# A change to a kernel

A Trainium2 kernel in Tile. Each change is traced through the code before it is run; then its result is given, and at the end why.

## The inputs

From the reference program:

~~~python
kernel_name = 'mk_conv_seq_d2_conv_nchw192_45ec43'
~~~

The reference program's inputs, by name, type and shape:

~~~text
x: float32 [8, 192, 64, 64]
L0_conv_W_in: float32 [384, 192]
L0_conv_W_dw: float32 [384, 1, 3, 3]
L0_conv_b_dw: float32 [384]
L0_conv_W_xd: float32 [16, 384]
L0_conv_W_w: float32 [4608, 16]
L0_conv_W_l: float32 [1536, 16]
L0_conv_W_u: float32 [1536, 16]
L0_conv_W_d: float32 [1536, 16]
L0_conv_w_m: float32 [4]
L0_conv_grn_gamma: float32 [384]
L0_conv_grn_beta: float32 [384]
L0_conv_ln_w: float32 [384]
L0_conv_ln_b: float32 [384]
L0_conv_W_out: float32 [192, 384]
L1_conv_norm1_g: float32 [192]
L1_conv_norm1_b: float32 [192]
L1_conv_qkv_w: float32 [576, 192]
L1_conv_qkv_b: float32 [576]
L1_conv_proj_w: float32 [192, 192]
L1_conv_proj_b: float32 [192]
L1_conv_rpb_table: float32 [225, 6]
L1_conv_temperature: float32 [6, 1, 1]
L1_conv_norm2_g: float32 [192]
L1_conv_norm2_b: float32 [192]
L1_conv_fc1_w: float32 [768, 192]
L1_conv_fc1_b: float32 [768]
L1_conv_fc2_w: float32 [192, 768]
L1_conv_fc2_b: float32 [192]
~~~

## The kernel

This version passes the check below. Parts that the changes do not touch are left out, as marked.

~~~python
import heapq
from contextlib import ExitStack
import numpy as np
import concourse.bass as bass
import concourse.tile as tile
from concourse import mybir
from concourse._compat import with_exitstack
from concourse.masks import make_identity
F32 = mybir.dt.float32
U8 = mybir.dt.uint8
AF = mybir.ActivationFunctionType
ALU = mybir.AluOpType
AX = mybir.AxisListType
PSUM = bass.MemoryType.PSUM
DRAM = bass.MemoryType.DRAM
P = 128
B, DM, H, W = 8, 192, 64, 64
DIN, ND, NS = 384, 4, 16
CT = DIN // P
CH = 8
HEADS, HD, WS = 6, 32, 8
HALF = DM // 2
NG = H // WS
GT = WS * W
NT = GT // P
FF = 4 * DM
NM = FF // P
NR = 3 * NT * 2
RG = 32
NEG = -100.0
LN_EXP = "natural_log_exp_and_others"
def view(ap, dims, offset=0):
    return bass.AP(ap.tensor, ap.offset + offset, [ap.ap[0]] + dims)
class Held:
    def __init__(self, pool, shape, name, bufs=None, tag=None, dtype=F32):
        self.args = pool, shape, dtype, name, tag or name, bufs or pool.bufs
        self.tag, self.bufs = (id(pool), tag or name), bufs or pool.bufs
        self.users, self.left, self.end, self.tile = [], 0, 0.0, None
    def make(self):
        pool, shape, dtype, name, tag, bufs = self.args
        self.tile = pool.tile(shape, dtype, name=name, tag=tag, bufs=bufs)
    def __call__(self):
        return self.tile
class Step:
    def __init__(self, engine, fn, cost, rank, lane, n):
        self.engine, self.fn, self.cost, self.rank, self.lane, self.n = engine, fn, cost, rank, lane, n
        self.before, self.after, self.makes, self.held = 0, [], [], []
        self.ready = self.start = self.end = 0.0
class Plan:
    HOP = 70.0
    TICK, ENTRY = 10240 / 3, 3060.0
    SLACK = 100.0
    def __init__(self):
        self.steps, self.writers, self.readers = [], {}, {}
        self.parts = {}
        self.rank, self.lane = 0.0, 0
# ... lines 57 to 90 left out
        s.before = len(deps)
# ... lines 92 to 94 left out
    def _index(self, items):
        for item in items:
            h = item[0] if isinstance(item, tuple) else item
            self.parts.setdefault(h, set()).add(item)
    def _overlaps(self, item, table):
        h = item[0] if isinstance(item, tuple) else item
        for k in self.parts.get(h, ()):
            if k in table and (k == item or not isinstance(k, tuple) or not isinstance(item, tuple)):
                yield k
# ... lines 104 to 107 left out
        def clock(k):
            if k not in full:
                full[k] = counted.get(k - 1, 0.0) >= self.ENTRY
            return 2.4 if full[k] else 1.2
        def stream(t, cycles, share):
            while cycles > 1e-6:
                k = int(t / self.TICK)
                rate = clock(k)
                m = min(cycles, ((k + 1) * self.TICK - t) * rate + 1e-3)
                counted[k] = counted.get(k, 0.0) + m * share
                cycles -= m
                t += m / rate
            return t
# ... lines 121 to 125 left out
        def startable(s):
            t, need = s.ready, {}
            for h in s.makes:
                q = queues[h.tag, s.lane]
                if q[first[h.tag, s.lane]] is not s:
                    return None
                need[h.tag] = need.get(h.tag, 0) + 1
            for tag, n in need.items():
                if len(slots[tag]) < n:
                    return None
                t = max(t, sorted(slots[tag])[n - 1])
            return t
# ... lines 138 to 196 left out
def tile_ss2d_then_window_attention(ctx: ExitStack, tc: tile.TileContext, a: dict, out: bass.AP):
    nc = tc.nc
    x = a["x"]
    const = ctx.enter_context(tc.tile_pool(name="const", bufs=1))
    queues = [nc.sync, nc.scalar]
    n_loads = 0
    def load(name, src=None, rows=None):
        nonlocal n_loads
        src = a[name] if src is None else src
        shape = list(src.shape)
        t = const.tile([rows or shape[0]] + shape[1:], F32, tag=name, name=name)
        if rows:
            nc.vector.memset(t[HALF:rows], 0.0)
        queues[n_loads % 2].dma_start(t[0 : shape[0]], src)
        n_loads += 1
        return t
    def blank(name, shape, value=None):
        t = const.tile(shape, F32, tag=name, name=name)
        if value is not None:
            nc.vector.memset(t, value)
        return t
    w_in = load("w_in", rows=P)
    vecs = load("vecs")
    w_xd = load("w_xd")
    w_g1 = load("w_g1")
    w_g2 = load("w_g2")
    w_m = load("w_m", a["w_m"].partition_broadcast(P))
    w_out = load("w_out")
    w_qk = load("w_qk", rows=P)
    w_v = load("w_v", rows=P)
    b_v = load("b_v")
    w_pr = load("w_pr", rows=P)
    n1_g = load("n1_g", a["n1_g"].partition_broadcast(P))
    n_cols = load("n_cols")
    temp = load("temp", a["temp"].partition_broadcast(P))
    rpb = load("rpb")
    w_f1 = load("w_f1", rows=P)
    w_f2 = load("w_f2")
    b_f2 = load("b_f2")
    b_dw, gamma, beta, ln_w, ln_b = (vecs[:, k, :] for k in range(5))
    n1_b, n2_g, n2_b = (n_cols[:, k, :] for k in range(3))
    ident = blank("ident", [P, P])
    make_identity(nc, ident)
    ones = blank("ones", [P, P], 1.0)
    mean384 = blank("mean384", [P, P], 1.0 / DIN)
    eps5 = blank("eps5", [P, 1], 1e-5)
    eps7 = blank("eps7", [P, 1], 1e-7)
    neg = blank("neg", [P, 64], NEG)
    hid = [[blank(f"hid{d}_{ct}", [P, (H + 2) * CH], 0.0) for ct in range(CT)] for d in range(ND)]
    xin = [blank(f"xin{k}", [P, WS, W + 2], 0.0) for k in range(2)]
    w_cv = blank("w_cv", [P, CT, 4, 3, RG], 0.0)
    strip = blank("strip", [P, 4, 4 * (W + 2)], 0.0)
    xt = blank("xt", [P, 2, 8, W], 0.0)
    sT, oT, xT = (blank(n, [P, 2, GT], 0.0) for n in ("sT", "oT", "xT"))
    for t in (sT, oT, xT):
        nc.vector.memset(t[HALF : HALF + 1, 1, :], 1.0)
    dram = ctx.enter_context(tc.tile_pool(name="dram", bufs=2, space=DRAM))
    pad = [dram.tile([DIN, H + 2, W + 2], F32, name=f"pad{k}", bufs=1) for k in range(2)]
    for k in range(2):
        for row in (0, H + 1):
            nc.sync.dma_start(
                pad[k][:, row, :].rearrange("(n p) w -> p n w", p=P), hid[0][0][:, 0 : CT * (W + 2)].rearrange("p (n w) -> p n w", n=CT)
            )
    with tc.tile_pool(name="prep", bufs=2) as prep, tc.tile_pool(name="prep_ps", bufs=2, space=PSUM) as prep_ps:
        w_dw = prep.tile([3 * RG, CT * 4 * 3], F32, name="w_dw")
        nc.sync.dma_start(w_dw, a["w_dw"])
        id3 = prep.tile([3 * RG, RG], F32, name="id3")
        nc.vector.tensor_add(id3, ident[0 : 3 * RG, 0:RG], ident[0 : 3 * RG, RG : 2 * RG])
        nc.vector.tensor_add(id3, id3, ident[0 : 3 * RG, 2 * RG : 3 * RG])
        nc.vector.tensor_mul(
# ... lines 267 to 273 left out
        wsum = prep.tile([P, CT], F32, name="wsum")
        nc.vector.tensor_reduce(wsum, w_out, AX.X, ALU.add, negate=True)
        nc.vector.tensor_scalar(wsum, wsum, 1.0 / DM, None, ALU.mult)
        for ct in range(CT):
            nc.vector.tensor_scalar(w_out[:, ct, :], w_out[:, ct, :], wsum[:, ct : ct + 1], None, ALU.add)
        def bias_row(name, dst, products, *more):
            n = dst.shape[-1]
            row = prep.tile([1, n], F32, name="row_" + name)
            nc.sync.dma_start(row, a[name])
            for at in range(0, n, 384):
                m = min(384, n - at)
                ps = prep_ps.tile([P, 512], F32, name="ps_pre")
                for k, (lhsT, rhs) in enumerate(products):
                    nc.tensor.matmul(
                        ps[0:1, 0:m], lhsT=lhsT, rhs=rhs[:, at : at + m], start=k == 0, stop=k == len(products) - 1
                    )
                nc.vector.tensor_add(row[:, at : at + m], row[:, at : at + m], ps[0:1, 0:m])
            for extra in more:
                got = prep.tile([1, n], F32, name="more_" + name)
                nc.sync.dma_start(got, a[extra])
                nc.vector.tensor_add(row, row, got)
            nc.sync.dma_start(dst[HALF : HALF + 1, 1, :], row)
        bias_row("b_qk", w_qk, [(n1_b[:, ci : ci + 1], w_qk[0:HALF, ci, :]) for ci in range(2)])
        for j in range(2):
            ps = prep_ps.tile([P, 512], F32, name="ps_pre")
            for ci in range(2):
                nc.tensor.matmul(
                    ps[0:HALF, 0:1],
                    lhsT=w_v[0:HALF, ci, j * HALF : (j + 1) * HALF],
                    rhs=n1_b[:, ci : ci + 1],
                    start=ci == 0,
                    stop=ci == 1,
                )
            nc.vector.tensor_add(b_v[:, j : j + 1], b_v[:, j : j + 1], ps[0:HALF, 0:1])
        bias_row("b_pr", w_pr, [(b_v[:, j : j + 1], w_pr[0:HALF, j, :]) for j in range(2)], "n1_br")
        bias_row("b_f1", w_f1, [(n2_b[:, ci : ci + 1], w_f1[0:HALF, ci, :]) for ci in range(2)])
        for ci in range(2):
            w = w_f1[0:HALF, ci, :]
            nc.vector.tensor_scalar(w, w, n2_g[:, ci : ci + 1], None, ALU.mult)
        top_b = prep.tile([P, 3], F32, name="top_b")
        nc.vector.tensor_reduce(top_b, rpb, AX.X, ALU.max)
        nc.vector.tensor_sub(rpb, rpb, top_b.unsqueeze(2).to_broadcast([P, 3, 64]))
    spool = ctx.enter_context(tc.tile_pool(name="scan", bufs=2))
    fpool = ctx.enter_context(tc.tile_pool(name="front", bufs=1))
    lpool = ctx.enter_context(tc.tile_pool(name="rows", bufs=3))
    small = ctx.enter_context(tc.tile_pool(name="small", bufs=2))
    g_ps = ctx.enter_context(tc.tile_pool(name="g_ps", bufs=1, space=PSUM))
    n_ps = ctx.enter_context(tc.tile_pool(name="n_ps", bufs=2, space=PSUM))
    u_ps = ctx.enter_context(tc.tile_pool(name="u_ps", bufs=2, space=PSUM))
    l_ps = ctx.enter_context(tc.tile_pool(name="l_ps", bufs=2, space=PSUM))
    nc.scalar.preload_act_table_set(LN_EXP)
    plan = Plan()
# ... lines 326 to 328 left out
    mm = lambda slots, n, share=1.0: (slots * n * 4.0, share)
    dma = lambda n=1: (350.0 * n, 2600.0)
    tiny = (150.0, 90.0)
    def bank(name="lp"):
        return Held(l_ps, [P, 512], name, tag="lp")
    def rsqrt(v, key, shape, name, gain=1.0):
        r = Held(small, shape, name + "_r")
        plan("ACT", tiny, lambda: nc.scalar.activation(r(), v(), AF.Ln), r=[key], w=[r])
        plan("ACT", tiny, lambda: nc.scalar.activation(r(), r(), AF.Exp, scale=-0.5), w=[r])
        def newton():
            nc.gpsimd.tensor_mul(v(), v(), r())
            nc.gpsimd.tensor_mul(v(), v(), r())
            nc.gpsimd.tensor_scalar(v(), v(), -0.5 * gain, 1.5 * gain, ALU.mult, ALU.add)
            nc.gpsimd.tensor_mul(v(), v(), r())
        plan("POOL", (900.0, 60.0), newton, r=[r], w=[key])
    def front(b, xs, xsT):
        xb = x[b].rearrange("(k p) h w -> p k h w", p=HALF)
        padded = pad[b % 2]
        def project(ct, s):
# ... lines 348 to 355 left out
            pin = bank()
            def products():
                out = pin().rearrange("p (h w) -> p h w", h=8)
                for k in range(2):
                    nc.tensor.matmul(
                        out, lhsT=w_in[:, k, ct * P : (ct + 1) * P], rhs=xt[:, k], start=k == 0, stop=k == 1
                    )
# ... lines 363 to 370 left out
            plan(
                "SP",
                dma(),
                lambda: nc.sync.dma_start(own[:, 8 * s + 1 : 8 * s + 9, :], cur),
                r=[("xin", s % 2)],
                w=[("pad", b % 2, ct, s)],
            )
        def convolve(ct, s):
            own = padded[ct * P : (ct + 1) * P]
            pc = bank()
            rows4 = strip.rearrange("p q (h w) -> p q h w", h=4)
            for k in range(2):
                def read(row=8 * s + 4 * k):
                    for dy in range(3):
                        nc.sync.dma_start(
                            strip[dy * RG : (dy + 1) * RG],
                            own[:, row + dy : row + dy + 4, :].rearrange("(q m) h w -> m q (h w)", m=RG),
                        )
                near = [("pad", b % 2, ct, n) for n in range(max(0, s + k - 1), min(NG, s + k + 1))]
                plan("SP", dma(3), read, r=near, w=["strip"])
                def products(k=k):
                    for dx in range(3):
                        for q in range(4):
                            nc.tensor.matmul(
                                pc()[q * RG : (q + 1) * RG, k * 256 : (k + 1) * 256].rearrange("p (h w) -> p h w", h=4),
                                lhsT=w_cv[:, ct, q, dx, :],
                                rhs=rows4[:, q, :, dx : dx + W],
                                start=dx == 0,
                                stop=dx == 2,
                            )
                plan("PE", mm(3, 256), products, r=["strip"], w=[(pc, k)])
            rows = slice(s * 64, (s + 1) * 64)
            st = Held(fpool, [P, CH, 64], "st")
            plan(
                "ACT",
                (650.0, 150.0),
                lambda: nc.scalar.activation(
                    st().rearrange("p t (i c) -> p i c t", c=CH),
                    pc().rearrange("p (i c t) -> p i c t", c=CH, t=CH),
                    AF.Identity,
                    bias=b_dw[:, ct : ct + 1],
                ),
                r=[pc],
                w=[st],
            )
            sn = Held(fpool, [P, 8, W], "sn")
            plan(
                "ACT",
                act(512),
                lambda: nc.scalar.activation(
                    sn(), pc().rearrange("p (h w) -> p h w", h=8), AF.Identity, bias=b_dw[:, ct : ct + 1]
                ),
                r=[pc],
                w=[sn],
            )
            plan("SP", dma(), lambda: nc.sync.dma_start(xs()[:, ct, :, rows], st()), r=[st], w=[(xs, ct, s)])
            plan("SP", dma(), lambda: nc.sync.dma_start(xsT()[:, ct, :, rows], sn()), r=[sn], w=[(xsT, ct, s)])
        for ct in range(CT):
            for s in range(NG + 1):
# ... lines 430 to 433 left out
                yield
    def scan(b, xs, xsT, z, made):
        gx = Held(small, [P, CT, CH], "gx")
        def by(ap, d):
            return ap.rearrange("p (i c) -> p i c", c=CH) if d % 2 == 0 else ap.rearrange("p (c i) -> p c i", c=CH)
        def state(d, ct, row=1):
            s = hid[d][ct]
            return view(s, [[1, 512]], row * CH) if d % 2 == 0 else view(s, [[H + 2, CH], [1, H]], row)
        def like(ap, d):
            return ap if d % 2 == 0 else by(ap, d)
        def proxy(t):
            x0 = Held(spool, [P, CT, 512], "x0", bufs=1)
            plan("SP", dma(), lambda: nc.sync.dma_start(x0(), xs()[:, :, t, :]), r=[xs], w=[x0])
            px = bank()
            def products():
                for ct in range(CT):
                    nc.tensor.matmul(px(), lhsT=w_xd[:, ct, :], rhs=x0()[:, ct, :], start=ct == 0, stop=ct == CT - 1)
# ... lines 451 to 462 left out
            return x0, xe, xo
        def project(dst, w, row, n, col, xp):
            rows = slice(row, row + n)
            nc.tensor.matmul(dst, lhsT=w[rows, col : col + P], rhs=xp[rows, :], start=True, stop=True)
        def tile_of(t, d, ct, xp, x0, y3, last):
# ... lines 468 to 482 left out
            def xv():
                v = by(flat(), d)
                return v[:, :, ::-1] if d == 2 else v[:, ::-1, :] if d == 3 else v
# ... lines 486 to 489 left out
                def start():
                    now = by(view(hid[d][ct], [[1, 512]], CH), d) if d % 2 == 0 else state(d, ct)
                    nc.vector.tensor_mul(now, by(pl(), d), xv())
                plan("DVE", vec(512), start, r=[pl, xd], w=[h_key])
            else:
                g = Held(g_ps, [P, 2, 512], "g")
                nb = Held(n_ps, [P, 512], "nb")
                def gates():
                    project(pl(), w_g1, 96, RG, ch, xp())
                    for r in range(2):
                        project(g()[:, r, :], w_g1, RG * r, RG, ch, xp())
                    project(nb(), w_g1, 64, RG, ch, xp())
# ... lines 502 to 508 left out
                plan("ACT", act(1024), lambda: nc.scalar.activation(ab(), g(), AF.Abs), r=[g], w=[ab])
                def by_state(dst, src, row, n):
                    if d % 2 == 0:
                        nc.vector.tensor_mul(dst, src, view(hid[d][ct], [[CH, n], [1, 512]], row * CH))
                    else:
                        nc.vector.tensor_mul(
                            dst.rearrange("p r (c i) -> p r c i", c=CH),
                            src.rearrange("p r (c i) -> p r c i", c=CH),
                            view(hid[d][ct], [[1, n], [H + 2, CH], [1, H]], row),
                        )
# ... lines 519 to 572 left out
                def both():
                    project(pd(), w_g2, 0, 64, ch, xp())
                    project(pu(), w_g2, 64, 64, ch, xp())
# ... lines 576 to 592 left out
                def onto():
                    y = by(yt(), 0)
                    if d == 2:
                        nc.gpsimd.tensor_add(y, y, by(dx(), 0))
                    else:
                        nc.gpsimd.tensor_add(y, y, dx().rearrange("p (c i) -> p i c", c=CH))
# ... lines 599 to 602 left out
            def means():
                for ct in range(CT):
                    nc.tensor.matmul(pm(), lhsT=mean384, rhs=y3()[:, ct, :], start=ct == 0, stop=ct == CT - 1)
# ... lines 606 to 616 left out
            def variances():
                for tt in range(NT):
                    for ct in range(CT):
                        nc.tensor.matmul(
                            pv()[:, tt : tt + 1],
                            lhsT=sq()[:, ct, tt * P : (tt + 1) * P],
                            rhs=mean384[:, 0:1],
                            start=ct == 0,
                            stop=ct == CT - 1,
                        )
# ... lines 627 to 693 left out
        def total():
            nc.vector.tensor_reduce(gn(), gx(), AX.X, ALU.add)
            nc.vector.tensor_scalar(gn(), gn(), 1e-18, None, ALU.max)
            nc.vector.tensor_copy(gr(), gn())
# ... lines 698 to 701 left out
        def mean_g():
            for ct in range(CT):
                nc.tensor.matmul(
                    pg()[:, 0:1], lhsT=mean384, rhs=gn()[:, ct : ct + 1], start=ct == 0, stop=ct == CT - 1
                )
        plan("PE", mm(3, 128), mean_g, r=[gn], w=[pg])
        sc, bb, rd = Held(small, [P, CT], "sc"), Held(small, [P, CT], "bb"), Held(small, [P, 1], "rd")
        wz = Held(small, [P, CT, DM], "wz")
        def weights():
            nc.vector.tensor_scalar(rd(), pg()[:, 0:1], 1e-6, None, ALU.add)
            nc.vector.reciprocal(rd(), rd())
            nc.vector.tensor_scalar(sc(), gn(), rd(), None, ALU.mult)
            nc.vector.tensor_mul(sc(), sc(), gamma)
            nc.vector.tensor_scalar(sc(), sc(), 1.0, None, ALU.add)
            nc.vector.tensor_mul(bb(), sc(), ln_b)
            nc.vector.tensor_add(bb(), bb(), beta)
            nc.vector.tensor_mul(sc(), sc(), ln_w)
            for ct in range(CT):
                nc.vector.tensor_scalar(wz()[:, ct, :], w_out[:, ct, :], sc()[:, ct : ct + 1], None, ALU.mult)
        plan("DVE", (2000.0, 80.0), weights, r=[pg, gn], w=[rd, sc, bb, wz])
        pb = bank()
        def bias():
            for ct in range(CT):
                nc.tensor.matmul(
                    pb()[0:1, 0:DM], lhsT=bb()[:, ct : ct + 1], rhs=w_out[:, ct, :], start=ct == 0, stop=ct == CT - 1
                )
        plan("PE", mm(3, DM), bias, r=[bb], w=[pb])
        bz = Held(small, [1, DM], "bz")
        plan("ACT", act(DM), lambda: nc.scalar.copy(bz(), pb()[0:1, 0:DM]), r=[pb], w=[bz])
        made[b] = wz, bz
        yield
    def window_row(b, g, z, wz, bz):
        def two_blocks(dst, key, src):
            for ci in range(2):
                pt = bank()
                def turn(ci=ci, pt=pt):
                    for tt in range(NT):
                        nc.tensor.transpose(
                            pt()[0:HALF, tt * P : (tt + 1) * P], src()[:, tt, ci * HALF : (ci + 1) * HALF], ident
                        )
                plan("PE", mm(4, P, 0.75), turn, r=[src], w=[pt])
                plan(
                    "ACT",
                    act(512),
                    lambda ci=ci, pt=pt: nc.scalar.copy(dst[0:HALF, ci, :], pt()[0:HALF, :]),
                    r=[pt],
                    w=[(key, ci)],
                )
        zg = Held(lpool, [P, CT, CH, 64], "six", bufs=2)
        plan("SP", dma(), lambda: nc.sync.dma_start(zg(), z()[:, :, :, g * 64 : (g + 1) * 64]), r=[z], w=[zg])
        s0 = Held(lpool, [P, NT, DM], "s0", bufs=2)
        junk = Held(lpool, [P, DM], "junk", bufs=1)
        for t2 in range(2):
            pz = bank()
            ss = Held(small, [P, 2], "ss")
            for k in range(2):
                def tokens(t2=t2, k=k, pz=pz):
                    tt = 2 * t2 + k
                    for ct in range(CT + 1):
                        for w in range(2):
                            half = pz()[64 * w : 64 * w + 64, k * DM : (k + 1) * DM]
                            if ct < CT:
                                tok = view(zg(), [[CH, 64]], ct * 512 + 2 * tt + w)
                                nc.tensor.matmul(half, lhsT=tok, rhs=wz()[:, ct, :], start=ct == 0, stop=False)
                            else:
                                nc.tensor.matmul(half, lhsT=ones[0:1, 0:64], rhs=bz(), start=False, stop=True)
                plan("PE", mm(4, DM, 0.8), tokens, r=[zg, wz, bz], w=[(pz, k)])
                plan(
                    "ACT",
                    (330.0, 195.0),
                    lambda k=k, pz=pz, ss=ss: nc.scalar.activation(
                        junk(), pz()[:, k * DM : (k + 1) * DM], AF.Square, accum_out=ss()[:, k : k + 1]
                    ),
                    r=[(pz, k)],
                    w=[junk, (ss, k)],
                )
# ... lines 778 to 783 left out
            rsqrt(ss, ss, [P, 2], "ss")
            def scaled(t2=t2, pz=pz, ss=ss):
                for k in range(2):
                    nc.vector.scalar_tensor_tensor(
                        s0()[:, 2 * t2 + k, :],
                        pz()[:, k * DM : (k + 1) * DM],
                        ss()[:, k : k + 1],
                        n1_g,
                        ALU.mult,
                        ALU.mult,
                    )
# ... lines 795 to 800 left out
        for tt in range(NT):
            pq = bank()
            def projected(tt=tt, pq=pq):
                tok = slice(tt * P, (tt + 1) * P)
                for ci in range(2):
                    nc.tensor.matmul(
                        pq()[:, 0:DIN], lhsT=sT[:, ci, tok], rhs=w_qk[:, ci, :], start=ci == 0, stop=ci == 1
                    )
# ... lines 809 to 836 left out
            def values(p2=p2, pv=pv):
                for k in range(2):
                    tok = slice((2 * p2 + k) * P, (2 * p2 + k + 1) * P)
                    for ci in range(2):
                        nc.tensor.matmul(
                            pv()[:, k * DM : (k + 1) * DM],
                            lhsT=sT[:, ci, tok],
                            rhs=w_v[:, ci, :],
                            start=ci == 0,
                            stop=ci == 1,
                        )
# ... lines 848 to 870 left out
        def unit():
            qk_h = qk().rearrange("p t (h d) -> p (t h) d", d=HD)
            nc.vector.tensor_mul(
                qk_h, qk_h, nn().rearrange("p t h -> p (t h)").unsqueeze(2).to_broadcast([P, NT * 12, HD])
            )
# ... lines 876 to 878 left out
        for k in range(4):
            pt = bank()
            def turn(k=k, pt=pt):
                for tt in range(NT):
                    nc.tensor.transpose(
                        pt()[0:HALF, tt * P : (tt + 1) * P], qk()[:, tt, k * HALF : (k + 1) * HALF], ident
                    )
# ... lines 886 to 894 left out
        at = Held(lpool, [P, NR, 64], "six", bufs=2)
        top, kth = (Held(small, [P, NR, 8], n, bufs=1) for n in ("top", "kth"))
        rd = Held(small, [P, NR], "rden")
        for r in range(3):
            pa = bank()
            rng = slice(r * WS, (r + 1) * WS)
            def scores(r=r, pa=pa):
                rows = slice(32 * r, 32 * r + 32)
                for w in range(WS):
                    tok = slice(w * 64, w * 64 + 64)
                    for j in range(2):
                        nc.tensor.matmul(
                            pa()[64 * j : 64 * j + 64, tok],
                            lhsT=qkT[0]()[rows, j, tok],
                            rhs=qkT[1]()[rows, j, tok],
                            start=True,
                            stop=True,
                        )
# ... lines 913 to 920 left out
            for i0 in range(r * WS, (r + 1) * WS, 4):
                def largest(i0=i0):
                    four = range(i0, i0 + 4)
                    rest = [small.tile([P, 64], F32, name="rest", bufs=4) for _ in four]
                    for i in four:
                        nc.vector.max(top()[:, i, :], at()[:, i, :])
                    for i in four:
                        nc.vector.match_replace(rest[i - i0], top()[:, i, :], at()[:, i, :], -3.0e38)
                    for i in four:
                        nc.vector.max(kth()[:, i, :], rest[i - i0])
# ... lines 931 to 935 left out
            def mask(rng=rng, less=less):
                nc.vector.tensor_tensor(
                    less(), at()[:, rng, :], kth()[:, rng, 7:].to_broadcast([P, WS, 64]), ALU.is_lt
                )
                nc.vector.copy_predicated(
                    at()[:, rng, :], less(), neg.unsqueeze(1).to_broadcast([P, WS, 64])
                )
# ... lines 943 to 962 left out
            def denominators(part=part, rng=rng):
                nc.vector.tensor_reduce(rd()[:, rng], part(), AX.X, ALU.add)
                nc.vector.reciprocal(rd()[:, rng], rd()[:, rng])
# ... lines 966 to 977 left out
        for r in range(3):
            pt = bank()
            def turn(r=r, pt=pt):
                for p in range(NT):
                    i = r * WS + 2 * p
                    nc.tensor.transpose(
                        pt()[:, p * P : (p + 1) * P], at()[:, i : i + 2, :].rearrange("p w m -> p (w m)"), ident
                    )
# ... lines 986 to 995 left out
        def attend():
            for p in range(NT):
                for j in range(2):
                    for r in range(3):
                        for w in range(2):
                            nc.tensor.matmul(
                                po[w]()[32 * r : 32 * r + 32, (j * NT + p) * 64 : (j * NT + p + 1) * 64],
                                lhsT=v()[64 * w : 64 * w + 64, p, j * HALF + 32 * r : j * HALF + 32 * r + 32],
                                rhs=aT()[64 * w : 64 * w + 64, r, p, 64 * j : 64 * j + 64],
                                start=True,
                                stop=True,
                            )
# ... lines 1008 to 1020 left out
        plan.lane = 3
        x2, xn = (Held(lpool, [P, NT, DM], n, bufs=1) for n in ("x2", "xn"))
        for t2 in range(2):
# ... lines 1024 to 1026 left out
            def projected(t2=t2, pp=pp):
                for k in range(2):
                    tok = slice((2 * t2 + k) * P, (2 * t2 + k + 1) * P)
                    for j in range(2):
                        nc.tensor.matmul(
                            pp()[:, k * DM : (k + 1) * DM],
                            lhsT=oT[:, j, tok],
                            rhs=w_pr[:, j, :],
                            start=j == 0,
                            stop=j == 1,
                        )
# ... lines 1038 to 1049 left out
            def moments(t2=t2, stats=stats, mv=mv):
                for k in range(2):
                    nc.vector.bn_stats(stats()[:, k, :], x2()[:, 2 * t2 + k, :])
                    nc.vector.bn_aggr(mv()[:, k, :], stats()[:, k, :])
# ... lines 1054 to 1062 left out
            def normed(t2=t2, mv=mv, sd=sd):
                for k in range(2):
                    tt = 2 * t2 + k
                    nc.vector.tensor_scalar(
                        xn()[:, tt, :], x2()[:, tt, :], mv()[:, k, 0:1], sd()[:, k : k + 1], ALU.subtract, ALU.mult
                    )
            plan("DVE", (600.0, 90.0), normed, r=[(x2, t2), mv, sd], w=[(xn, t2)])
            yield
        two_blocks(xT, "xT", xn)
        yield
        for hf in range(2):
            hd = Held(lpool, [P, NM, 256], "hd", bufs=1)
            for m2 in range(NM // 2):
                ph = bank()
                def widened(hf=hf, m2=m2, ph=ph):
                    tok = slice(hf * 256, hf * 256 + 256)
                    for k in range(2):
                        cols = slice((2 * m2 + k) * P, (2 * m2 + k + 1) * P)
                        for ci in range(2):
                            nc.tensor.matmul(
                                ph()[:, k * 256 : (k + 1) * 256],
                                lhsT=w_f1[:, ci, cols],
                                rhs=xT[:, ci, tok],
                                start=ci == 0,
                                stop=ci == 1,
                            )
                plan("PE", mm(4, 256), widened, r=["xT"], w=[ph])
                plan(
                    "ACT",
                    act(512),
                    lambda hd=hd, m2=m2, ph=ph: nc.scalar.copy(
                        hd()[:, 2 * m2 : 2 * m2 + 2, :].rearrange("p k n -> p (k n)"), ph()
                    ),
                    r=[ph],
                    w=[(hd, m2)],
                )
                yield
            def gelu(hd=hd):
                nc.scalar.activation(hd(), hd(), AF.Gelu)
                nc.scalar.preload_act_table_set(LN_EXP)
            plan("ACT", (4000.0, 120.0), gelu, w=[hd])
            yield
            pf = bank()
            def narrowed(hf=hf, hd=hd, pf=pf):
                for k in range(2):
                    dst = pf()[0:HALF, k * 256 : (k + 1) * 256]
                    for m in range(NM):
                        nc.tensor.matmul(
                            dst,
                            lhsT=w_f2[:, m, k * HALF : (k + 1) * HALF],
                            rhs=hd()[:, m, :],
                            start=m == 0,
                            stop=False,
                        )
                    for q in range(2):
                        nc.tensor.matmul(
                            dst[:, q * P : (q + 1) * P],
                            lhsT=x2()[:, 2 * hf + q, k * HALF : (k + 1) * HALF],
                            rhs=ident,
                            start=False,
                            stop=q == 1,
                        )
            plan("PE", mm(14, 256, 0.75), narrowed, r=[hd, x2], w=[pf])
            ot = Held(lpool, [HALF, 2, WS, 32], "ot", bufs=1)
            def results(pf=pf, ot=ot):
                for k in range(2):
                    nc.scalar.activation(
                        ot()[:, k].rearrange("p i (c t) -> p c t i", c=4),
                        pf()[0:HALF, k * 256 : (k + 1) * 256].rearrange("p (c t i) -> p c t i", c=4, t=CH),
                        AF.Identity,
                        bias=b_f2[:, k : k + 1],
                    )
            plan("ACT", (1150.0, 120.0), results, r=[pf], w=[ot])
            def put(hf=hf, ot=ot):
                o = out[b].rearrange("(k p) h w -> p k h w", p=HALF)[:, :, g * WS : (g + 1) * WS]
                for k in range(2):
                    nc.sync.dma_start(o[:, k, :, 32 * hf : 32 * hf + 32], ot()[:, k])
            plan("SP", dma(2), put, r=[ot], w=[("out", b, g, hf)])
            yield
        plan.lane = 1
    def windows(b, z, made):
        for g in range(NG):
            yield from window_row(b, g, z, *made[b])
    def written_down(b, lane, length, ahead, steps):
        plan.lane = lane
        k = 0
        plan.rank = b - ahead
        for _ in steps:
            k += 1
            plan.rank = b + min(1.0, k / length) - ahead
    made, scans, sums = {}, {}, {}
    for b in range(-1, B + 1):
        if 0 <= b < B:
            sums[b] = Held(dram, [P, CT, CH, 512], "z")
            written_down(b, 0, CH * 12 + 1, 0.2, scan(b, *scans[b], sums[b], made))
        if 0 <= b - 1 < B:
            written_down(b, 1, NG * 30, 0.1, windows(b - 1, sums[b - 1], made))
        if b + 1 < B:
            scans[b + 1] = tuple(Held(dram, [P, CT, CH, 512], n) for n in ("xs", "xsT"))
            written_down(b, 2, CT * 9, 0.0, front(b + 1, *scans[b + 1]))
    kinds = mybir.EngineType
    with tc.manual_schedule(engines={kinds.PE, kinds.Activation, kinds.DVE, kinds.Pool, kinds.SP}):
        for s in plan.order():
            for h in s.makes:
                h.make()
            s.fn()
def _laid_out(i):
    z = lambda *s: np.zeros(s, np.float32)
    f = lambda n: np.asarray(i[n])
    rows = lambda a, n: np.ascontiguousarray(a.reshape(-1, n, a.shape[-1]).transpose(1, 0, 2))
    cols = lambda a, n: np.ascontiguousarray(a.reshape(-1, n).T)
    L0, L1 = "L0_conv_", "L1_conv_"
    w_xd = z(P, CT, P)
    w_g1, w_g2 = z(P, ND * DIN), z(P, ND * DIN)
    for r in range(4):
        w_xd[:, :, RG * r : RG * r + NS] = rows(f(L0 + "W_xd").T, P)
    gates = f(L0 + "W_w").reshape(3, ND * DIN, NS)
    for r, w in enumerate([gates[0], gates[1], gates[2], f(L0 + "W_l")]):
        w_g1[RG * r : RG * r + NS] = w.T
    w_g2[0:NS], w_g2[64 : 64 + NS] = f(L0 + "W_d").T, f(L0 + "W_u").T
    qkv_w = f(L1 + "qkv_w").reshape(3, 3, 2, HD, DM).transpose(0, 2, 1, 3, 4)
    qkv_b = f(L1 + "qkv_b").reshape(3, 3, 2, HD).transpose(0, 2, 1, 3)
    proj = f(L1 + "proj_w").reshape(DM, 3, 2, HD).transpose(2, 1, 3, 0)
    at = np.stack(np.meshgrid(np.arange(WS), np.arange(WS), indexing="ij")).reshape(2, -1)
    at = at.reshape(2, WS, WS).transpose(0, 2, 1).reshape(2, -1)
    rel = at[:, :, None] - at[:, None, :] + WS - 1
    rpb = f(L1 + "rpb_table")[rel[0] * (2 * WS - 1) + rel[1]]
    rpb = rpb.reshape(64, 64, 3, 2).transpose(3, 0, 2, 1).reshape(P, 3, 64)
    vec = [f(L0 + n) for n in ("b_dw", "grn_gamma", "grn_beta", "ln_w", "ln_b")]
    ncol = [f(L1 + n) for n in ("norm1_b", "norm2_g", "norm2_b")]
    laid = {
        "x": f("x"),
        "w_in": rows(f(L0 + "W_in").T, HALF),
        "w_dw": f(L0 + "W_dw").reshape(CT, 4, RG, 3, 3).transpose(3, 2, 0, 1, 4).reshape(3 * RG, CT * 12),
        "vecs": np.stack([cols(v, P) for v in vec], 1),
        "w_xd": w_xd,
        "w_g1": w_g1,
        "w_g2": w_g2,
        "w_m": f(L0 + "w_m"),
        "w_out": rows(f(L0 + "W_out").T, P),
        "w_qk": rows(qkv_w[:2].reshape(2 * DM, DM).T, HALF),
        "b_qk": qkv_b[:2].reshape(1, 2 * DM),
        "w_v": rows(qkv_w[2].reshape(DM, DM).T, HALF),
        "b_v": cols(qkv_b[2].reshape(DM), HALF),
        "w_pr": rows(proj.reshape(DM, DM), HALF),
        "b_pr": f(L1 + "proj_b").reshape(1, DM),
        "n1_g": f(L1 + "norm1_g"),
        "n1_br": f(L1 + "norm1_b").reshape(1, DM),
        "n_cols": np.stack([cols(v, HALF) for v in ncol], 1),
        "temp": f(L1 + "temperature").reshape(3, 2).T.reshape(HEADS),
        "rpb": rpb,
        "w_f1": rows(f(L1 + "fc1_w").T, HALF),
        "b_f1": f(L1 + "fc1_b").reshape(1, FF),
        "w_f2": rows(f(L1 + "fc2_w").T, P),
        "b_f2": cols(f(L1 + "fc2_b"), HALF),
    }
    return {k: np.ascontiguousarray(v) for k, v in laid.items()}
def kernel(**inputs):
    import concourse.bacc as bacc
    from concourse.bass_utils import run_bass_kernel_spmd
    nc = bacc.Bacc("TRN2", target_bir_lowering=False, num_devices=1)
    arrays = {f"in_{k}_dram": v for k, v in _laid_out(inputs).items()}
    args = {
        n[3:-5]: nc.dram_tensor(n, v.shape, mybir.dt.from_np(v.dtype), kind="ExternalInput").ap()
        for n, v in arrays.items()
    }
    out = nc.dram_tensor("out_0_dram", (B, DM, H, W), F32, kind="ExternalOutput").ap()
    with tile.TileContext(nc) as tc:
        tile_ss2d_then_window_attention(tc, args, out)
    r = run_bass_kernel_spmd(nc, [arrays], core_ids=[0])
    return r.results[0]["out_0_dram"]
~~~

## The check

Each version is built for the chip and then run in the instruction-level simulator with its race detector on. The run must end, and the outputs must be finite and agree with the reference within bounds. A version can fail by a data race, a semaphore race, a deadlock, NaN or inf, wrong values, a read of memory that it has not written, or a refusal by the build. The simulator fills memory that was never written with NaN and refuses most reads of bytes that still belong to an earlier tile. Tile gives a tile its slot at its first write; tiles of one tag take their slots in the order in which the code first writes them, while other ready work may be reordered; a deadlock over slots is found when the kernel is built.

## Change 1, to the kernel above

~~~diff
--- before.py
+++ after.py
@@ -227,14 +227,16 @@
     b_v = load("b_v")
     w_pr = load("w_pr", rows=P)
     n1_g = load("n1_g", a["n1_g"].partition_broadcast(P))
-    n_cols = load("n_cols")
+    n1_b = load("n1_b")
+    n2_gb = load("n2_gb")
     temp = load("temp", a["temp"].partition_broadcast(P))
     rpb = load("rpb")
-    w_f1 = load("w_f1", rows=P)
+    w_f1 = load("w_f1")
+    b_f1 = load("b_f1")
     w_f2 = load("w_f2")
     b_f2 = load("b_f2")
     b_dw, gamma, beta, ln_w, ln_b = (vecs[:, k, :] for k in range(5))
-    n1_b, n2_g, n2_b = (n_cols[:, k, :] for k in range(3))
+    n2_g, n2_b = (n2_gb[:, k, :] for k in range(2))
     ident = blank("ident", [P, P])
     make_identity(nc, ident)
     ones = blank("ones", [P, P], 1.0)
@@ -245,10 +247,11 @@
     hid = [[blank(f"hid{d}_{ct}", [P, (H + 2) * CH], 0.0) for ct in range(CT)] for d in range(ND)]
     xin = [blank(f"xin{k}", [P, WS, W + 2], 0.0) for k in range(2)]
     w_cv = blank("w_cv", [P, CT, 4, 3, RG], 0.0)
-    strip = blank("strip", [P, 4, 4 * (W + 2)], 0.0)
+    strips = [blank(f"strip{k}", [P, 4, 4 * (W + 2)], 0.0) for k in range(2)]
     xt = blank("xt", [P, 2, 8, W], 0.0)
-    sT, oT, xT = (blank(n, [P, 2, GT], 0.0) for n in ("sT", "oT", "xT"))
-    for t in (sT, oT, xT):
+    xT = blank("xT", [P, 2, GT])
+    sT, oT = (blank(n, [P, 2, GT], 0.0) for n in ("sT", "oT"))
+    for t in (sT, oT):
         nc.vector.memset(t[HALF : HALF + 1, 1, :], 1.0)
     dram = ctx.enter_context(tc.tile_pool(name="dram", bufs=2, space=DRAM))
     pad = [dram.tile([DIN, H + 2, W + 2], F32, name=f"pad{k}", bufs=1) for k in range(2)]
@@ -306,9 +309,16 @@
                 )
             nc.vector.tensor_add(b_v[:, j : j + 1], b_v[:, j : j + 1], ps[0:HALF, 0:1])
         bias_row("b_pr", w_pr, [(b_v[:, j : j + 1], w_pr[0:HALF, j, :]) for j in range(2)], "n1_br")
-        bias_row("b_f1", w_f1, [(n2_b[:, ci : ci + 1], w_f1[0:HALF, ci, :]) for ci in range(2)])
+        ps = prep_ps.tile([P, 512], F32, name="ps_pre")
+        for m in range(NM):
+            cols = slice(m * P, (m + 1) * P)
+            for ci, n in enumerate((P, 64)):
+                nc.tensor.matmul(
+                    ps[:, m : m + 1], lhsT=w_f1[0:n, ci, cols], rhs=n2_b[0:n, ci : ci + 1], start=ci == 0, stop=ci == 1
+                )
+        nc.vector.tensor_add(b_f1, b_f1, ps[:, 0:NM])
         for ci in range(2):
-            w = w_f1[0:HALF, ci, :]
+            w = w_f1[:, ci, :]
             nc.vector.tensor_scalar(w, w, n2_g[:, ci : ci + 1], None, ALU.mult)
         top_b = prep.tile([P, 3], F32, name="top_b")
         nc.vector.tensor_reduce(top_b, rpb, AX.X, ALU.max)
@@ -378,17 +388,18 @@
         def convolve(ct, s):
             own = padded[ct * P : (ct + 1) * P]
             pc = bank()
-            rows4 = strip.rearrange("p q (h w) -> p q h w", h=4)
             for k in range(2):
-                def read(row=8 * s + 4 * k):
+                strip = strips[k]
+                def read(row=8 * s + 4 * k, strip=strip):
                     for dy in range(3):
                         nc.sync.dma_start(
                             strip[dy * RG : (dy + 1) * RG],
                             own[:, row + dy : row + dy + 4, :].rearrange("(q m) h w -> m q (h w)", m=RG),
                         )
                 near = [("pad", b % 2, ct, n) for n in range(max(0, s + k - 1), min(NG, s + k + 1))]
-                plan("SP", dma(3), read, r=near, w=["strip"])
-                def products(k=k):
+                plan("SP", dma(3), read, r=near, w=[("strip", k)])
+                rows4 = strip.rearrange("p q (h w) -> p q h w", h=4)
+                def products(k=k, rows4=rows4):
                     for dx in range(3):
                         for q in range(4):
                             nc.tensor.matmul(
@@ -398,7 +409,7 @@
                                 start=dx == 0,
                                 stop=dx == 2,
                             )
-                plan("PE", mm(3, 256), products, r=["strip"], w=[(pc, k)])
+                plan("PE", mm(3, 256), products, r=[("strip", k)], w=[(pc, k)])
             rows = slice(s * 64, (s + 1) * 64)
             st = Held(fpool, [P, CH, 64], "st")
             plan(
@@ -757,14 +768,14 @@
             for k in range(2):
                 def tokens(t2=t2, k=k, pz=pz):
                     tt = 2 * t2 + k
-                    for ct in range(CT + 1):
+                    for ct in range(CT):
                         for w in range(2):
                             half = pz()[64 * w : 64 * w + 64, k * DM : (k + 1) * DM]
-                            if ct < CT:
-                                tok = view(zg(), [[CH, 64]], ct * 512 + 2 * tt + w)
-                                nc.tensor.matmul(half, lhsT=tok, rhs=wz()[:, ct, :], start=ct == 0, stop=False)
-                            else:
-                                nc.tensor.matmul(half, lhsT=ones[0:1, 0:64], rhs=bz(), start=False, stop=True)
+                            tok = view(zg(), [[CH, 64]], ct * 512 + 2 * tt + w)
+                            nc.tensor.matmul(half, lhsT=tok, rhs=wz()[:, ct, :], start=ct == 0, stop=False)
+                    nc.tensor.matmul(
+                        pz()[:, k * DM : (k + 1) * DM], lhsT=ones[0:1, :], rhs=bz(), start=False, stop=True
+                    )
                 plan("PE", mm(4, DM, 0.8), tokens, r=[zg, wz, bz], w=[(pz, k)])
                 plan(
                     "ACT",
@@ -1068,76 +1079,84 @@
                     )
             plan("DVE", (600.0, 90.0), normed, r=[(x2, t2), mv, sd], w=[(xn, t2)])
             yield
-        two_blocks(xT, "xT", xn)
+        for ci in range(2):
+            pt = bank()
+            def turn(ci=ci, pt=pt):
+                for tt in range(NT):
+                    cols = slice(tt * P, (tt + 1) * P)
+                    if ci == 0:
+                        nc.tensor.transpose(pt()[:, cols], xn()[:, tt, 0:P], ident)
+                    for k in range(2 * ci):
+                        nc.tensor.matmul(
+                            pt()[64 * k : 64 * k + 64, cols], lhsT=xn()[:, tt, P:DM], rhs=ident, start=True, stop=True
+                        )
+            plan("PE", mm(4, P), turn, r=[xn], w=[pt])
+            plan("ACT", act(GT), lambda ci=ci, pt=pt: nc.scalar.copy(xT[:, ci, :], pt()), r=[pt], w=[("xT", ci)])
         yield
-        for hf in range(2):
-            hd = Held(lpool, [P, NM, 256], "hd", bufs=1)
-            for m2 in range(NM // 2):
-                ph = bank()
-                def widened(hf=hf, m2=m2, ph=ph):
-                    tok = slice(hf * 256, hf * 256 + 256)
-                    for k in range(2):
-                        cols = slice((2 * m2 + k) * P, (2 * m2 + k + 1) * P)
-                        for ci in range(2):
-                            nc.tensor.matmul(
-                                ph()[:, k * 256 : (k + 1) * 256],
-                                lhsT=w_f1[:, ci, cols],
-                                rhs=xT[:, ci, tok],
-                                start=ci == 0,
-                                stop=ci == 1,
-                            )
-                plan("PE", mm(4, 256), widened, r=["xT"], w=[ph])
+        hd = Held(lpool, [P, NM, GT], "hd", bufs=1)
+        for m2 in range(NM // 2):
+            ph = [bank() for _ in range(2)]
+            def widened(m2=m2, ph=ph):
+                for k in range(2):
+                    cols = slice((2 * m2 + k) * P, (2 * m2 + k + 1) * P)
+                    nc.tensor.matmul(ph[k](), lhsT=w_f1[:, 0, cols], rhs=xT[:, 0, :], start=True, stop=False)
+                for k in range(2):
+                    cols = slice((2 * m2 + k) * P, (2 * m2 + k + 1) * P)
+                    own = slice(64 * k, 64 * k + 64)
+                    nc.tensor.matmul(ph[k](), lhsT=w_f1[own, 1, cols], rhs=xT[own, 1, :], start=False, stop=True)
+            plan("PE", mm(3, GT), widened, r=["xT"], w=ph)
+            for k in range(2):
                 plan(
                     "ACT",
-                    act(512),
-                    lambda hd=hd, m2=m2, ph=ph: nc.scalar.copy(
-                        hd()[:, 2 * m2 : 2 * m2 + 2, :].rearrange("p k n -> p (k n)"), ph()
+                    act(600),
+                    lambda m=2 * m2 + k, p=ph[k]: nc.scalar.activation(
+                        hd()[:, m, :], p(), AF.Identity, bias=b_f1[:, m : m + 1]
                     ),
-                    r=[ph],
-                    w=[(hd, m2)],
-                )
-                yield
-            def gelu(hd=hd):
-                nc.scalar.activation(hd(), hd(), AF.Gelu)
-                nc.scalar.preload_act_table_set(LN_EXP)
-            plan("ACT", (4000.0, 120.0), gelu, w=[hd])
+                    r=[ph[k]],
+                    w=[(hd, 2 * m2 + k)],
+                )
             yield
+        def gelu():
+            nc.scalar.activation(hd(), hd(), AF.Gelu)
+            nc.scalar.preload_act_table_set(LN_EXP)
+        plan("ACT", (5400.0, 120.0), gelu, w=[hd])
+        yield
+        o = out[b, :, g * WS : (g + 1) * WS, :]
+        for ci in range(2):
             pf = bank()
-            def narrowed(hf=hf, hd=hd, pf=pf):
-                for k in range(2):
-                    dst = pf()[0:HALF, k * 256 : (k + 1) * 256]
-                    for m in range(NM):
-                        nc.tensor.matmul(
-                            dst,
-                            lhsT=w_f2[:, m, k * HALF : (k + 1) * HALF],
-                            rhs=hd()[:, m, :],
-                            start=m == 0,
-                            stop=False,
-                        )
-                    for q in range(2):
-                        nc.tensor.matmul(
-                            dst[:, q * P : (q + 1) * P],
-                            lhsT=x2()[:, 2 * hf + q, k * HALF : (k + 1) * HALF],
-                            rhs=ident,
-                            start=False,
-                            stop=q == 1,
-                        )
-            plan("PE", mm(14, 256, 0.75), narrowed, r=[hd, x2], w=[pf])
-            ot = Held(lpool, [HALF, 2, WS, 32], "ot", bufs=1)
-            def results(pf=pf, ot=ot):
-                for k in range(2):
-                    nc.scalar.activation(
-                        ot()[:, k].rearrange("p i (c t) -> p c t i", c=4),
-                        pf()[0:HALF, k * 256 : (k + 1) * 256].rearrange("p (c t i) -> p c t i", c=4, t=CH),
-                        AF.Identity,
-                        bias=b_f2[:, k : k + 1],
-                    )
-            plan("ACT", (1150.0, 120.0), results, r=[pf], w=[ot])
-            def put(hf=hf, ot=ot):
-                o = out[b].rearrange("(k p) h w -> p k h w", p=HALF)[:, :, g * WS : (g + 1) * WS]
-                for k in range(2):
-                    nc.sync.dma_start(o[:, k, :, 32 * hf : 32 * hf + 32], ot()[:, k])
-            plan("SP", dma(2), put, r=[ot], w=[("out", b, g, hf)])
+            n = GT // (ci + 1)
+            def narrowed(ci=ci, pf=pf):
+                def sums(lhsT, rhs, at, k, **flags):
+                    dst = pf()[64 * k : 64 * k + 64] if ci else pf()
+                    nc.tensor.matmul(dst[:, at : at + rhs.shape[-1]], lhsT=lhsT, rhs=rhs, **flags)
+                chs = slice(P, DM) if ci else slice(0, P)
+                for m in range(NM):
+                    for k in range(ci + 1):
+                        sums(w_f2[:, m, chs], hd()[:, m, k * 256 :][:, 0:n], 0, k, start=m == 0, stop=False)
+                for q in range(n // P):
+                    for k in range(ci + 1):
+                        sums(x2()[:, 2 * k + q, chs], ident, q * P, k, start=False, stop=q == n // P - 1)
+            plan("PE", mm(7, n), narrowed, r=[hd, x2], w=[pf])
+            ot = Held(lpool, [P, WS, n // WS], f"ot{ci}", bufs=1)
+            plan(
+                "ACT",
+                (1150.0 if ci == 0 else 680.0, 120.0),
+                lambda ci=ci, pf=pf, ot=ot, n=n: nc.scalar.activation(
+                    ot().rearrange("p i ct -> p ct i"),
+                    pf()[:, 0:n].rearrange("p (ct i) -> p ct i", i=WS),
+                    AF.Identity,
+                    bias=b_f2[:, ci : ci + 1],
+                ),
+                r=[pf],
+                w=[ot],
+            )
+            def put(ci=ci, ot=ot):
+                if ci == 0:
+                    nc.sync.dma_start(o[0:P], ot())
+                else:
+                    for k in range(2):
+                        nc.sync.dma_start(o[P:DM, :, 32 * k : 32 * k + 32], ot()[64 * k : 64 * k + 64])
+            plan("SP", dma(1 + ci), put, r=[ot], w=[("out", b, g, ci)])
             yield
         plan.lane = 1
     def windows(b, z, made):
@@ -1156,7 +1175,7 @@
             sums[b] = Held(dram, [P, CT, CH, 512], "z")
             written_down(b, 0, CH * 12 + 1, 0.2, scan(b, *scans[b], sums[b], made))
         if 0 <= b - 1 < B:
-            written_down(b, 1, NG * 30, 0.1, windows(b - 1, sums[b - 1], made))
+            written_down(b, 1, NG * 25, 0.1, windows(b - 1, sums[b - 1], made))
         if b + 1 < B:
             scans[b + 1] = tuple(Held(dram, [P, CT, CH, 512], n) for n in ("xs", "xsT"))
             written_down(b, 2, CT * 9, 0.0, front(b + 1, *scans[b + 1]))
@@ -1189,7 +1208,7 @@
     rpb = f(L1 + "rpb_table")[rel[0] * (2 * WS - 1) + rel[1]]
     rpb = rpb.reshape(64, 64, 3, 2).transpose(3, 0, 2, 1).reshape(P, 3, 64)
     vec = [f(L0 + n) for n in ("b_dw", "grn_gamma", "grn_beta", "ln_w", "ln_b")]
-    ncol = [f(L1 + n) for n in ("norm1_b", "norm2_g", "norm2_b")]
+    twice = lambda a: np.stack([a[0:P], np.concatenate([a[P:DM]] * 2)], 1)
     laid = {
         "x": f("x"),
         "w_in": rows(f(L0 + "W_in").T, HALF),
@@ -1208,19 +1227,20 @@
         "b_pr": f(L1 + "proj_b").reshape(1, DM),
         "n1_g": f(L1 + "norm1_g"),
         "n1_br": f(L1 + "norm1_b").reshape(1, DM),
-        "n_cols": np.stack([cols(v, HALF) for v in ncol], 1),
+        "n1_b": cols(f(L1 + "norm1_b"), HALF),
+        "n2_gb": np.stack([twice(f(L1 + n)) for n in ("norm2_g", "norm2_b")], 1),
         "temp": f(L1 + "temperature").reshape(3, 2).T.reshape(HEADS),
         "rpb": rpb,
-        "w_f1": rows(f(L1 + "fc1_w").T, HALF),
-        "b_f1": f(L1 + "fc1_b").reshape(1, FF),
+        "w_f1": twice(f(L1 + "fc1_w").T),
+        "b_f1": cols(f(L1 + "fc1_b"), P),
         "w_f2": rows(f(L1 + "fc2_w").T, P),
-        "b_f2": cols(f(L1 + "fc2_b"), HALF),
+        "b_f2": twice(f(L1 + "fc2_b")),
     }
     return {k: np.ascontiguousarray(v) for k, v in laid.items()}
 def kernel(**inputs):
     import concourse.bacc as bacc
     from concourse.bass_utils import run_bass_kernel_spmd
-    nc = bacc.Bacc("TRN2", target_bir_lowering=False, num_devices=1)
+    nc = bacc.Bacc("TRN2", target_bir_lowering=False, num_devices=1, dynamic_dma_scratch_size=512)
     arrays = {f"in_{k}_dram": v for k, v in _laid_out(inputs).items()}
     args = {
         n[3:-5]: nc.dram_tensor(n, v.shape, mybir.dt.from_np(v.dtype), kind="ExternalInput").ap()
~~~

### Trace

1. Hunks in order.
   - Loads: `n1_b`, `n2_gb`, `b_f1` replace `n_cols`, and `w_f1` loses its padded rows.
   - Blanks: two `strips` replace `strip`. `xT` has no fill and no ones row.
   - Prep: the fc1 bias comes from 12 matmuls into `ps[:, m]`. The `n2_g` scaling covers all 128 partitions.
   - `convolve`: keys `("strip", k)`.
   - `tokens`: one K=1 bias matmul over 128 partitions.
   - Window tail: `xT` is laid out as 128 + 64 twice, `hd` is [P, 6, 512], `widened` takes two `lp` banks, `narrowed` runs per `ci`, and the outputs are `ot0`, `ot1`.
   - Length constant: 30 becomes 25.
   - Host: `twice`.
   - Builder: DMA scratch is 512.

2. Host shapes. `twice(fc1_w.T)` stacks rows 0:128 and rows 128:192 repeated, giving [128, 2, 768]. `b_f2` becomes [128, 2]. `n2_gb` is [128, 2, 2], so `n2_gb[:, k, :]` is [128, 2]. `n1_b` is [96, 2], which matches `w_qk[0:HALF]`. `b_f1` is [128, 6], with column m holding channels 128m to 128m+127. Every new name is loaded before its first read.

3. Prep matmuls. For m=0: K=128 with start, then K=64 on rows 0:64 with stop, both into column 0. m=5 does the same in column 5. Does a later start damage an earlier column? It clears bits over the bank, not data, and each column's pair is finished before the next start, as the Trainium skill's PSUM page describes. The copied rows 64:128 of block 1 are not summed, so nothing counts twice. `n2_g` scaling follows as a write after those reads, and Tile orders it.

4. Strips. `read` binds `strip=strip` and `products` binds `rows4=rows4`. For k=0 both are strips[0], and for k=1 both are strips[1]. Rows 96:128 are zero from `blank`. The keys ("strip", 0) and ("strip", 1) keep the reader and writer of each buffer paired.

5. `tokens`. ct=0 starts partitions 0:64 and then 64:128, in different quadrants. ct=2 accumulates. The last matmul has lhsT `ones[0:1, :]` (K=1, M=128) and rhs `bz()` of 192 columns, so its output is [128, 192] on set bits. It adds the same bias as the two removed halves did.

6. `xT`. For ci=0 there are four [128, 128] transposes filling 512 columns. For ci=1, `range(2)` writes partitions 0:64 and 64:128 with K=128, M=64, N=128. The copies fill all of `xT[:, ci, :]`, so the missing memset leaves nothing unwritten. The ones row is not needed, since `b_f1` is applied as the ACT bias.

7. `widened`. ph[0] gets K=128, then rows 0:64. ph[1] gets K=128, then rows 64:128. Do different row tiles meet in one bank? The two K=64 matmuls go to different tiles, ph[0] and ph[1], which are separate banks. Two slots of tag `lp` are asked for at once. `startable` tests `len(slots[tag]) < n` with n=2, and `l_ps` has bufs=2, so in the plan's order the request can be met without holding one bank while waiting. `order` is partly left out. Row g+1's `widened` comes after row g's `narrowed` in lane 3's queue, so `hd` can be released first.

8. Space. `hd` grows by 6144 bytes, the strip by 4224, and outputs by 1024 plus small vectors, about 11.4 KiB. The scratch shrinks from 16 KiB to 512 bytes, and all printed DMAs issue from sync or scalar. The total cannot be formed from the printed lines, but the growth is covered by the release.

9. Late binding in the tail. Functions run only at the end, in `for s in plan.order(): ... s.fn()`, after `written_down` has exhausted every generator. `hd`, `o`, `x2` and `xn` are bound once per `window_row` call, so late reading is safe for them. `m=2 * m2 + k` and `p=ph[k]` are defaults.

10. What does `n` hold inside `narrowed`? The loop sets `n = GT // (ci + 1)`: 512 at ci=0 and 256 at ci=1. The header is `def narrowed(ci=ci, pf=pf):`, so `n` is not bound. It is a free variable of the `window_row` frame, and its last value is 256. Every deferred `narrowed`, ci=0 included, therefore sees 256.

11. By hand for ci=0. `hd()[:, m, k * 256 :][:, 0:n]` with k=0 is tokens 0:256. `sums` writes `dst[:, 0 : 256]` for m=0..5. `range(n // P)` is range(2), so the residual goes to columns 0:128 and 128:256 only, with x2 blocks 0 and 1. Columns 256:512 of this `pf` are written by nobody. For ci=1, 256 is the intended value: k=0 and k=1 fill partitions 0:64 and 64:128, columns 0:256.

12. The reader. The ACT step's lambda has `n=n`, bound at definition, so for ci=0 it is 512. It reads `pf()[:, 0:n]`, columns 0:512, into `ot0`, whose shape [P, 8, 64] was also made with 512. Could another line have filled columns 256:512 under this tile? `pf = bank()` is a fresh Held, and its only write is `plan("PE", mm(7, n), narrowed, ..., w=[pf])`. The bank was last used by another `lp` tile, such as ph[k] with 512 written columns, so those bytes still belong to that earlier tile. The simulator refuses such a read.

13. Remaining places. `put` binds ci and ot. `o[0:P]` is [128, 8, 64], matching ot0; `o[P:DM, :, 32k:32k+32]` is [64, 8, 32], matching each half of ot1. The constant NG * 25 only changes ranks.

14. Forecast. Steps 3 to 8 show no earlier certain fault in the prep, front or scan. The fault in steps 10 to 12 lies on every schedule and is met at the first window row's ci=0 output: half of the `pf` bank is read without being written. Wrong values would follow only if the read were allowed. The expected first failure is a read of memory that this tile never wrote.

Verdict before the run: it reads memory that it has not written, or goes out of bounds (chance of passing: 2 in 100).

### Result

The version read memory that it had not written, or went out of bounds.

~~~text
RuntimeError: Attempt to read data for psum tensor lp_8528 (id: 822) accessed memory that's potentially conflicting with
  - lp_8437 (line 41, id: 815)
~~~

## Trying a fix

Steps 10 to 12 found it: `narrowed` reads `n` late. The refused tensor lp_8528 (id 822) fits the `ci=0` bank `pf`, half written; lp_8437 (line 41, id 815) is the earlier tile still owning bytes there. Binding `n` at definition gives writer and reader the same width.

~~~diff
--- before.py
+++ after.py
@@ -1126,5 +1126,5 @@
             pf = bank()
             n = GT // (ci + 1)
-            def narrowed(ci=ci, pf=pf):
+            def narrowed(ci=ci, pf=pf, n=n):
                 def sums(lhsT, rhs, at, k, **flags):
                     dst = pf()[64 * k : 64 * k + 64] if ci else pf()
~~~

With `n=n`, the `ci=0` call writes columns 0:512 from six `hd` blocks and four `x2` blocks, exactly what its ACT step reads; `ci=1` keeps 256. No tile, slot or byte is added. The build already succeeded, so slot deadlock and lack of space are unlikely. What remains is a value or ordering fault hidden behind the first one, but the printed layouts of `w_f2`, `b_f2` and the output agree. Chance of passing: 92 in 100.

The patched version passed the check.

The pass confirms that the unbound `n` was the only fault the check met in the failing version. The patched version was not run on a chip. The patch cures the fault: the ci=0 body now computes all 512 columns. It adds no order and gives up no part of the change. The same binding could have been made in the `plan` call, if `narrowed` took `n` as a parameter and a lambda with the defaults `n=n` and `narrowed=narrowed` passed it on; a lambda without those defaults would read both names late as well.

## Why change 1 failed

The deciding rule is Python's late binding of closures, and it comes from the code: a free name is looked up when the body runs, at `s.fn()`. Before the change, `narrowed` bound `hf`, `hd` and `pf` in its header and used the constant 256, so no size changed with the loop. A chip would be harmed: by the code, `ot0` would carry leftover PSUM data for half the tokens of channels 0 to 127 (not run).

The trace in hindsight. The forecast was right, and steps 10 to 12 decided it. Step 8 is false where it says "about 11.4 KiB": 6144 + 4224 + 1024 is 11392 bytes, about 11.1 KiB, and the small vectors add only tens of bytes. Step 7's claim that "Row g+1's `widened` comes after row g's `narrowed`" rested on the partly left-out `order`. Step 12's "such as ph[k]" was a guess at the earlier owner, which the message names only by its tag and number. The patched version passed with only `n=n` added, so in the check (build and simulator) the doubts on two `lp` slots, space and the smaller DMA scratch are settled.

To carry over. When a change makes a loop-dependent size such as `n` an input to deferred closures, check that every closure that runs after the loop has moved on keeps its own value of it, for instance by a default argument, and compare the range the producer writes at run time with the range its consumer reads.
